# A change to a kernel

A Trainium2 kernel in Tile. Each change is traced through the code before it is run; then its result is given, and at the end why.

## The inputs

From the reference program:

~~~python
kernel_name = 'mk_adaln_ffn_d1_seqx_r4_7b7b92'
~~~

The reference program's inputs, by name, type and shape:

~~~text
x: float32 [8, 256, 1024]
itok_B_3_7: int32 [8]
L0_cond_weight: float32 [8, 1024, 1024]
L0_ffn_base_W: float32 [1024, 1024]
L0_ffn_base_b: float32 [1024]
L0_ffn_router_W: float32 [15, 1024]
L0_ffn_router_b: float32 [15]
L0_ffn_A: float32 [8, 16, 1024]
L0_ffn_B: float32 [8, 1024, 16]
L0_ffn_expert_map: int32 [15]
~~~

## The kernel

This version passes the check below.

~~~python
from contextlib import ExitStack
import concourse.bass as bass
import concourse.tile as tile
from concourse import mybir
from concourse._compat import with_exitstack
from concourse.bass import ds, ts
from concourse.masks import make_identity
F32 = mybir.dt.float32
I32 = mybir.dt.int32
AF = mybir.ActivationFunctionType
ALU = mybir.AluOpType
AX = mybir.AxisListType
SCALING = 32.0 / 16.0
@with_exitstack
def kernel_body(
    ctx: ExitStack,
    tc: tile.TileContext,
    xq: bass.AP,
    xr: bass.AP,
    ids: bass.AP,
    wq: bass.AP,
    bq: bass.AP,
    base_b: bass.AP,
    ar: bass.AP,
    router_b: bass.AP,
    bT: bass.AP,
    emap: bass.AP,
    outq: bass.AP,
):
    nc = tc.nc
    P = 128
    B = ids.shape[1]
    S = 256
    KC = 8
    KH = 4
    OH = 512
    NA = wq.shape[0]
    N = emap.shape[1]
    ER = bT.shape[0]
    E = (N + 1) // 2
    R = ER // E
    GB = 4
    NTT = S // P
    assert ER == P and E == 8 and B % GB == 0
    const = ctx.enter_context(tc.tile_pool(name="const", bufs=1))
    ypool = ctx.enter_context(tc.tile_pool(name="y", bufs=1))
    wpool = ctx.enter_context(tc.tile_pool(name="w", bufs=8))
    dram = ctx.enter_context(
        tc.tile_pool(name="scratch", bufs=1, space=bass.MemoryType.DRAM)
    )
    NS = 4
    left_raw = dram.tile([7, P, NS, 4 * P], F32, name="left_raw")
    left_sum = dram.tile([7, P, NS, 3 * P], F32, name="left_sum")
    ids_sb = const.tile([1, B], I32, name="ids_sb")
    nc.sync.dma_start(ids_sb, ids)
    rb = const.tile([P, N], F32, name="rb")
    nc.scalar.dma_start(rb, router_b.to_broadcast([P, N]))
    em_i = const.tile([P, N], I32, name="em_i")
    nc.scalar.dma_start(em_i, emap.to_broadcast([P, N]))
    bb = const.tile([P, KC], F32, name="bb")
    nc.scalar.dma_start(bb, base_b)
    ys = [
        ypool.tile([P, 2, 2, 2, 2, 2, S], F32, name=f"y{g}") for g in range(B // GB)
    ]
    hwTs = [const.tile([P, 2, 2, S], F32, name=f"hwT{g}") for g in range(B // GB)]
    up = const.tile([P, 3, 2, S], F32, name="up")
    upd = const.tile([P, 3, S], F32, name="upd")
    def project(b, ar_sb, rpool, ps_h, order=(0, 1)):
        y = ys[b // GB]
        th, bi = b % GB // 2, b % 2
        h = rpool.tile([P, NTT, ER], F32, name="h")
        lg = rpool.tile([P, NTT, N], F32, name="lg")
        ph = ps_h.tile([P, NTT, ER + N], F32, name="ph")
        for j in order:
            for k in range(KC):
                nc.tensor.matmul(
                    ph[:, j],
                    lhsT=y[:, k // KH, th, k % KH // 2, bi, k % 2, ts(j, P)],
                    rhs=ar_sb[:, k, :],
                    start=(j == order[0] and k == 0),
                    stop=(k == KC - 1),
                    skip_group_check=True,
                )
        nc.scalar.copy(h, ph[:, :, :ER])
        nc.vector.tensor_add(
            lg, ph[:, :, ER:], rb.unsqueeze(1).to_broadcast([P, NTT, N])
        )
        mx = rpool.tile([P, NTT], F32, name="mx")
        nc.vector.tensor_reduce(mx, lg, AX.X, ALU.max)
        nc.vector.tensor_sub(lg, lg, mx.unsqueeze(2).to_broadcast([P, NTT, N]))
        ex = rpool.tile([P, NTT, N], F32, name="ex")
        nc.scalar.activation(ex, lg, AF.Exp)
        return h, ex
    def weigh(h, ex, route, rpool):
        den = rpool.tile([P, NTT], F32, name="den")
        nc.vector.tensor_reduce(den, ex, AX.X, ALU.add)
        rden = rpool.tile([P, NTT], F32, name="rden")
        nc.vector.reciprocal(rden, den)
        pr = rpool.tile([P, NTT, N], F32, name="pr")
        nc.vector.tensor_mul(pr, ex, rden.unsqueeze(2).to_broadcast([P, NTT, N]))
        top = rpool.tile([P, NTT, 8], F32, name="top")
        rest = rpool.tile([P, NTT, N], F32, name="rest")
        for j in range(NTT):
            nc.vector.max(out=top[:, j, :], in_=pr[:, j, :])
        for j in range(NTT):
            nc.vector.match_replace(
                out=rest[:, j, :],
                in_to_replace=top[:, j, :],
                in_values=pr[:, j, :],
                imm_value=0.0,
            )
        kept = rpool.tile([P, NTT, N], F32, name="kept")
        nc.vector.tensor_sub(kept, pr, rest)
        w = rpool.tile([P, NTT, E], F32, name="w")
        for j in range(NTT):
            kr = rpool.tile([P, E, N], F32, name="kr")
            nc.vector.tensor_mul(
                kr, route, kept[:, j, :].unsqueeze(1).to_broadcast([P, E, N])
            )
            nc.vector.tensor_reduce(w[:, j, :], kr, AX.X, ALU.add)
        hw = rpool.tile([P, NTT, ER], F32, name="hw")
        nc.vector.tensor_mul(
            hw.rearrange("p j (e r) -> p (j e) r", r=R),
            h.rearrange("p j (e r) -> p (j e) r", r=R),
            w.rearrange("p j e -> p (j e)").unsqueeze(2).to_broadcast([P, NTT * E, R]),
        )
        return hw
    def turn(b, hw, ident, ps_t):
        pt = ps_t.tile([P, S], F32, name="pt")
        for j in range(NTT):
            nc.tensor.transpose(pt[:, ts(j, P)], hw[:, j, :], ident)
        nc.scalar.copy(hwTs[b // GB][:, b % GB // 2, b % 2, :], pt)
    with ExitStack() as phase:
        cpool = phase.enter_context(tc.tile_pool(name="c1", bufs=1))
        xpool = phase.enter_context(tc.tile_pool(name="x", bufs=2))
        tpool = phase.enter_context(tc.tile_pool(name="t", bufs=2))
        rpool = phase.enter_context(tc.tile_pool(name="route", bufs=2))
        mpool = phase.enter_context(tc.tile_pool(name="m", bufs=1))
        prep = phase.enter_context(tc.tile_pool(name="prep", bufs=1))
        ps = phase.enter_context(
            tc.tile_pool(name="ps", bufs=2, space=bass.MemoryType.PSUM)
        )
        ps_h = phase.enter_context(
            tc.tile_pool(name="ps_h", bufs=1, space=bass.MemoryType.PSUM)
        )
        ps_t = phase.enter_context(
            tc.tile_pool(name="ps_t", bufs=1, space=bass.MemoryType.PSUM)
        )
        ident = cpool.tile([P, P], F32, name="ident")
        make_identity(nc, ident)
        em_f = cpool.tile([P, N], F32, name="em_f")
        nc.vector.tensor_copy(em_f, em_i)
        route = cpool.tile([P, E, N], F32, name="route")
        for e in range(E):
            nc.vector.tensor_scalar(
                route[:, e, :], em_f, float(e), SCALING, ALU.is_equal, ALU.mult
            )
        ar_sb = cpool.tile([P, KC, ER + N], F32, name="ar_sb")
        def block(acc, left, right, first, k_outer=False):
            order = [(m, k) for m in range(KH) for k in range(KH)]
            if k_outer:
                order.sort(key=lambda mk: mk[1])
            for n, (m, k) in enumerate(order):
                nc.tensor.matmul(
                    acc[:, m // 2, m % 2, :],
                    lhsT=left[:, k, ts(m, P)],
                    rhs=right[:, k, :],
                    start=(first and n == 0),
                    stop=(k == KH - 1),
                    skip_group_check=True,
                )
        spare = prep.tile([P, 28, P], F32, name="spare")
        def prepare_load(n):
            blocks = 12 if n < NS else 16
            nc.sync.dma_start(
                spare[:, :blocks].rearrange("p q o -> p (q o)"),
                bq[n % NS, :, : blocks * P],
            )
        def prepare(n):
            add, sub = nc.vector.tensor_add, nc.vector.tensor_sub
            ls = 3 if n < NS else 4
            raw = spare[:, : 4 * ls].rearrange("p (l q) o -> p l q o", l=ls)
            summed = spare[:, 4 * ls : 7 * ls].rearrange("p (l q) o -> p l q o", l=ls)
            if ls == 4:
                add(raw[:, 2], raw[:, 3], raw[:, 2])
                sub(raw[:, 3], raw[:, 0], raw[:, 3])
                sub(raw[:, 0], raw[:, 2], raw[:, 0])
                sub(raw[:, 1], raw[:, 1], raw[:, 0])
            add(summed[:, :, 0], raw[:, :, 2], raw[:, :, 3])
            sub(summed[:, :, 1], summed[:, :, 0], raw[:, :, 0])
            sub(raw[:, :, 2], raw[:, :, 0], raw[:, :, 2])
            sub(summed[:, :, 2], raw[:, :, 1], summed[:, :, 1])
            lo = 3 if ls == 4 else 0
            for t, u in ((left_raw, raw), (left_sum, summed)):
                nc.sync.dma_start(
                    t[lo : lo + ls, :, n % NS].rearrange("l p f -> p l f"),
                    u.rearrange("p l q o -> p l (q o)"),
                )
        def load(b):
            x = xpool.tile([P, 2, 2, KH, P], F32, name="x")
            q = {}
            def load_x(i, j):
                nc.sync.dma_start(
                    x[:, i, j].rearrange("p k t -> p (k t)"),
                    xq[b, :, ts(2 * i + j, KH * P)],
                )
            def load_w(name, i, parts=1):
                q[name] = wpool.tile([P, KH, OH], F32, name="wt")
                t, w = q[name].rearrange("p k o -> p (k o)"), KH * OH // parts
                for n in range(parts):
                    nc.sync.dma_start(
                        t[:, ts(n, w)],
                        wq[ds(adapter, 1), i, :, ts(n, w)].rearrange("e p f -> p (e f)"),
                    )
            if b == 0:
                load_x(0, 0)
            else:
                nc.sync.dma_start(x.rearrange("p i j k t -> p (i j k t)"), xq[b])
            adapter = nc.sync.value_load(ids_sb[0:1, b : b + 1], min_val=0, max_val=NA - 1)
            if b == 0:
                load_w("a11", 0, 4)
                load_x(1, 0)
                load_w("a12", 1, 4)
                load_x(0, 1)
                load_x(1, 1)
            else:
                load_w("a11", 0)
                load_w("a12", 1)
            load_w("a22", 3)
            load_w("a21", 2)
            return x, q
        def turns(x):
            b11, b12, b21, b22 = x[:, 0, 0], x[:, 0, 1], x[:, 1, 0], x[:, 1, 1]
            t1 = tpool.tile([P, KH, P], F32, name="t1")
            nc.vector.tensor_sub(t1, b12, b11)
            t2 = tpool.tile([P, KH, P], F32, name="t2")
            nc.vector.tensor_sub(t2, b22, t1)
            t4 = tpool.tile([P, KH, P], F32, name="t4")
            nc.vector.tensor_sub(t4, b21, t2)
            nc.vector.tensor_sub(b12, b22, b12)
            return t1, t2, t4
        def first_sum(q):
            q["s1"] = wpool.tile([P, KH, OH], F32, name="wt")
            nc.vector.tensor_add(q["s1"], q["a21"], q["a22"])
        def other_sums(q):
            q["s2"] = wpool.tile([P, KH, OH], F32, name="wt")
            nc.vector.tensor_sub(q["s2"], q["s1"], q["a11"])
            if q is first:
                q["s4"] = wpool.tile([P, KH, OH], F32, name="wt")
                nc.vector.tensor_sub(q["s4"], q["a12"], q["s2"])
                nc.vector.tensor_sub(q["a21"], q["a11"], q["a21"])
            else:
                nc.vector.tensor_sub(q["a21"], q["a11"], q["a21"])
                q["s4"] = wpool.tile([P, KH, OH], F32, name="wt")
                nc.vector.tensor_sub(q["s4"], q["a12"], q["s2"])
        EN = mybir.EngineType
        phase.enter_context(
            tc.manual_schedule(engines={EN.PE, EN.DVE, EN.Activation, EN.SP})
        )
        x, q = load(0)
        first = q
        nc.sync.dma_start(ar_sb.rearrange("p k n -> p (k n)"), ar)
        t1, t2, t4 = turns(x)
        first_sum(q)
        other_sums(q)
        waiting = None
        for b in range(B):
            last = b == B - 1
            def out(oh, th):
                return ys[b // GB][:, oh, b % GB // 2, :, b % 2, :, ts(th, P)]
            b11, b12, b21, b22 = x[:, 0, 0], x[:, 0, 1], x[:, 1, 0], x[:, 1, 1]
            if not last:
                x, nq = load(b + 1)
            if b > 0:
                prepare(b - 1)
            prepare_load(b)
            if b == 1:
                nc.sync.dma_start(up[:, :2].rearrange("p h q o -> p (h q o)"), bT)
            pa = ps.tile([P, 2, 2, P], F32, name="pa")
            pb = ps.tile([P, 2, 2, P], F32, name="pb")
            pc = ps.tile([P, 2, 2, P], F32, name="pc")
            m1 = mpool.tile([P, 2, 2, P], F32, name="m1")
            u2 = mpool.tile([P, 2, 2, P], F32, name="u2")
            m5 = mpool.tile([P, 2, 2, P], F32, name="m5")
            block(pa, q["a11"], b11, True, b == 0)
            nc.scalar.copy(m1, pa)
            if waiting:
                turn(*waiting, ident, ps_t)
            block(pb, q["a12"], b21, True, b == 0)
            nc.vector.tensor_add(out(0, 0), pb, m1)
            if b == 0:
                pd = ps.tile([P, 2, 2, P], F32, name="pb")
                block(pd, q["a22"], t4, True)
                nc.scalar.copy(out(1, 0), pd)
            if not last:
                nt1, nt2, nt4 = turns(x)
            block(pc, q["s1"], t1, True)
            nc.scalar.copy(m5, pc)
            block(pa, q["s2"], t2, False)
            nc.scalar.copy(u2, pa)
            if b > 0:
                h, ex = project(b - 1, ar_sb, rpool, ps_h)
            if not last:
                first_sum(nq)
            if b == 0:
                block(pc, q["s4"], b22, False)
                block(pa, q["a21"], b12, False)
                nc.vector.tensor_add(out(1, 1), pa, m5)
                nc.vector.tensor_add(out(1, 0), pa, out(1, 0))
            else:
                block(pa, q["a21"], b12, False)
                nc.vector.tensor_add(out(1, 1), pa, m5)
                hw = weigh(h, ex, route, rpool)
                waiting = b - 1, hw
                block(pc, q["s4"], b22, False)
                if last:
                    nc.vector.tensor_add(out(0, 1), pc, u2)
                    prepare(b)
                block(pa, q["a22"], t4, False)
                nc.scalar.copy(out(1, 0), pa)
            if not last:
                other_sums(nq)
                q, t1, t2, t4 = nq, nt1, nt2, nt4
                nc.vector.tensor_add(out(0, 1), pc, u2)
            if b == 1:
                nc.vector.tensor_sub(up[:, 2], up[:, 0], up[:, 1])
                nc.vector.tensor_sub(upd, up[:, :, 0], up[:, :, 1])
        turn(*waiting, ident, ps_t)
        h, ex = project(B - 1, ar_sb, rpool, ps_h, (1, 0))
        turn(B - 1, weigh(h, ex, route, rpool), ident, ps_t)
    with ExitStack() as phase:
        tpool = phase.enter_context(tc.tile_pool(name="t2", bufs=1))
        lpool = phase.enter_context(tc.tile_pool(name="l2", bufs=8))
        mpool = phase.enter_context(tc.tile_pool(name="m2", bufs=1))
        qpool = phase.enter_context(tc.tile_pool(name="q2", bufs=6))
        xpool = phase.enter_context(tc.tile_pool(name="x2", bufs=3))
        ps = phase.enter_context(
            tc.tile_pool(name="ps", bufs=2, space=bass.MemoryType.PSUM)
        )
        def block(acc, left, right, first, up=None, hw=None):
            for mi in range(2):
                for k in range(2):
                    nc.tensor.matmul(
                        acc[:, mi, :],
                        lhsT=left[:, 2 * k + mi, :],
                        rhs=right[:, k, :],
                        start=(first and mi == 0 and k == 0),
                        stop=(up is None and k == 1),
                        skip_group_check=True,
                    )
                if up is not None:
                    nc.tensor.matmul(
                        acc[:, mi, :],
                        lhsT=up[:, ts(mi, P)],
                        rhs=hw,
                        start=False,
                        stop=True,
                        skip_group_check=True,
                    )
        def product(left, right, base, into, u=None, hw=None):
            ra = wpool.tile([P, NS, 4 * P], F32, name="wt")
            nc.sync.dma_start(
                ra.rearrange("p s f -> p (s f)"), left_raw[left].rearrange("p s f -> p (s f)")
            )
            su = wpool.tile([P, NS, 3 * P], F32, name="wt")
            nc.sync.dma_start(
                su.rearrange("p s f -> p (s f)"), left_sum[left].rearrange("p s f -> p (s f)")
            )
            a11, a12, s3, a22 = (ra[:, :, ts(n, P)] for n in range(4))
            s1, s2, s4 = (su[:, :, ts(n, P)] for n in range(3))
            b11, b12, b21, b22 = right[:, 0, 0], right[:, 0, 1], right[:, 1, 0], right[:, 1, 1]
            def minus(x, y):
                t = lpool.tile([P, 2, S], F32, name="lt")
                nc.vector.tensor_sub(t, x, y)
                return t
            t1 = minus(b12, b11)
            t2 = minus(b22, t1)
            t3 = minus(b22, b12)
            t4 = minus(b21, t2)
            def take(dst, acc, i, j):
                if base is None:
                    nc.scalar.copy(dst, acc)
                else:
                    nc.vector.tensor_add(dst, acc, base(i, j))
            def term(i, j):
                if u is None:
                    return ()
                if (i, j) == (0, 1):
                    return upd[:, u, :], hw[:, 1, :]
                return up[:, u, i, :], hw[:, j, :]
            pa = ps.tile([P, 2, S], F32, name="pa")
            pb = ps.tile([P, 2, S], F32, name="pb")
            pc = ps.tile([P, 2, S], F32, name="pc")
            c11, c12, c21, c22 = into(0, 0), into(0, 1), into(1, 0), into(1, 1)
            block(pa, a11, b11, True)
            take(c11, pa, 0, 0)
            block(pc, s1, t1, True, *term(1, 1))
            take(c22, pc, 1, 1)
            block(pa, s2, t2, False)
            take(c12, pa, 0, 1)
            block(pb, a12, b21, True, *term(0, 0))
            nc.vector.tensor_add(c11, pb, c11)
            yield 0, 0, c11
            block(pa, s3, t3, False)
            nc.vector.tensor_add(c22, pa, c22)
            yield 1, 1, c22
            block(pc, s4, b22, False, *term(0, 1))
            nc.vector.tensor_add(c12, pc, c12)
            yield 0, 1, c12
            block(pa, a22, t4, False, *term(1, 0))
            take(c21, pa, 1, 0)
            yield 1, 0, c21
        def fresh(i, j):
            return qpool.tile([P, 2, S], F32, name="q")
        for g in range(B // GB):
            y, hw = ys[g], hwTs[g]
            def finish(oh, th, i, j, q):
                n = ((g * 2 + oh) * 2 + th) * 4 + 2 * i + j
                xt = xpool.tile([P, 2, S], F32, name="xt")
                nc.sync.dma_start(xt.rearrange("p m t -> p (m t)"), xr[n])
                for mi in range(2):
                    c = oh * KH + 2 * i + mi
                    nc.vector.scalar_tensor_tensor(
                        q[:, mi], xt[:, mi], bb[:, c : c + 1], q[:, mi], ALU.add, ALU.add
                    )
                nc.sync.dma_start(outq[n], q.rearrange("p m t -> p (m t)"))
            def flat(t):
                return t.rearrange("p i j k o -> p (i j k o)")
            b11, b12, b21, b22 = y[:, 0, 0], y[:, 0, 1], y[:, 1, 0], y[:, 1, 1]
            u = mpool.tile([P, 2, 2, 2, S], F32, name="u")
            v = mpool.tile([P, 2, 2, 2, S], F32, name="v")
            def at(t):
                return lambda i, j: t[:, i, j]
            for _ in product(0, b11, None, at(u)):
                pass
            for r in product(1, b21, at(u), fresh, 0, hw[:, 0]):
                finish(0, 0, *r)
            nc.vector.tensor_sub(flat(b11), flat(b12), flat(b11))
            t2 = tpool.tile([P, 2, 2, 2, S], F32, name="t2")
            nc.vector.tensor_sub(flat(t2), flat(b22), flat(b11))
            for _ in product(3, t2, at(u), at(u)):
                pass
            for _ in product(5, b11, at(u), at(v), 1, hw[:, 1]):
                pass
            for r in product(4, b22, at(v), fresh, 2, hw[:, 1]):
                finish(0, 1, *r)
            nc.vector.tensor_sub(flat(b12), flat(b22), flat(b12))
            for i, j, q in product(6, b12, None, fresh):
                nc.vector.tensor_add(u[:, i, j], u[:, i, j], q)
                nc.vector.tensor_add(q, v[:, i, j], q)
                finish(1, 1, i, j, q)
            nc.vector.tensor_sub(flat(b21), flat(b21), flat(t2))
            for r in product(2, b21, at(u), fresh, 1, hw[:, 0]):
                finish(1, 0, *r)
def kernel(**inputs):
    import numpy as _np
    import concourse.bacc as _bacc
    import concourse.tile as _tile
    from concourse import mybir as _mybir
    from concourse.bass_utils import run_bass_kernel_spmd as _run
    a = {name: _np.asarray(v) for name, v in inputs.items()}
    x = a["x"]
    nb, ns, d = x.shape
    down = a["L0_ffn_A"].reshape(-1, d)
    up = a["L0_ffn_B"].transpose(0, 2, 1).reshape(-1, d)
    both = _np.concatenate([down, a["L0_ffn_router_W"]], axis=0).T
    def quarters(w):
        w = w.reshape(-1, 2, d // 2, 2, d // 256, 128).transpose(0, 1, 3, 5, 4, 2)
        return w.reshape(-1, 4, 128, d // 256 * (d // 2))
    base = a["L0_ffn_base_W"].reshape(2, 2, 2, 128, 2, 2, 2, 128)
    base = base.transpose(6, 2, 7, 0, 4, 1, 5, 3).reshape(4, 128, 4, -1)
    base = base[:, :, [0, 1, 3, 2]]
    laid = {
        "xq": x.reshape(nb, 2, 128, 2, d // 256, 128)
        .transpose(0, 5, 3, 1, 4, 2)
        .reshape(nb, 128, -1),
        "xr": x.reshape(nb // 4, 2, 2, ns, 2, 2, 2, 128)
        .transpose(0, 4, 1, 5, 2, 7, 6, 3)
        .reshape(nb // 4 * 16, 128, -1),
        "ids": a["itok_B_3_7"].reshape(1, nb),
        "wq": quarters(a["L0_cond_weight"]),
        "bq": base.reshape(4, 128, -1),
        "base_b": a["L0_ffn_base_b"].reshape(d // 128, 128).T,
        "ar": both.reshape(d // 128, 128, -1).transpose(1, 0, 2).reshape(128, -1),
        "router_b": a["L0_ffn_router_b"].reshape(1, -1),
        "bT": up,
        "emap": a["L0_ffn_expert_map"].reshape(1, -1),
    }
    nc = _bacc.Bacc("TRN2", target_bir_lowering=False, num_devices=1)
    arrays, args = {}, []
    for name, v in laid.items():
        v = _np.ascontiguousarray(v)
        arrays[f"in_{name}_dram"] = v
        args.append(
            nc.dram_tensor(
                f"in_{name}_dram", v.shape, _mybir.dt.from_np(v.dtype), kind="ExternalInput"
            ).ap()
        )
    shape = laid["xr"].shape
    args.append(nc.dram_tensor("out_0_dram", shape, F32, kind="ExternalOutput").ap())
    with _tile.TileContext(nc) as tc:
        kernel_body(tc, *args)
    r = _run(nc, [arrays], core_ids=[0])
    got = r.results[0]["out_0_dram"]
    got = got.reshape(nb // 4, 2, 2, 2, 2, 128, 2, ns).transpose(0, 2, 4, 7, 1, 3, 6, 5)
    return _np.ascontiguousarray(got).reshape(nb, ns, d)
~~~

## The check

Each version is built for the chip and then run in the instruction-level simulator with its race detector on. The run must end, and the outputs must be finite and agree with the reference within bounds. A version can fail by a data race, a semaphore race, a deadlock, NaN or inf, wrong values, a read of memory that it has not written, or a refusal by the build. The simulator fills memory that was never written with NaN and refuses most reads of bytes that still belong to an earlier tile. Tile gives a tile its slot at its first write; tiles of one tag take their slots in the order in which the code first writes them, while other ready work may be reordered; a deadlock over slots is found when the kernel is built.

## Change 1, to the kernel above

~~~diff
--- before.py
+++ after.py
@@ -337,27 +337,30 @@
         ps = phase.enter_context(
             tc.tile_pool(name="ps", bufs=2, space=bass.MemoryType.PSUM)
         )
+        ps_e = phase.enter_context(
+            tc.tile_pool(name="ps_e", bufs=1, space=bass.MemoryType.PSUM)
+        )
         def block(acc, left, right, first, up=None, hw=None):
             for mi in range(2):
                 for k in range(2):
                     nc.tensor.matmul(
-                        acc[:, mi, :],
+                        acc[mi][:, mi, :],
                         lhsT=left[:, 2 * k + mi, :],
                         rhs=right[:, k, :],
-                        start=(first and mi == 0 and k == 0),
+                        start=(first and k == 0 and (mi == 0 or acc[0] is not acc[1])),
                         stop=(up is None and k == 1),
                         skip_group_check=True,
                     )
                 if up is not None:
                     nc.tensor.matmul(
-                        acc[:, mi, :],
+                        acc[mi][:, mi, :],
                         lhsT=up[:, ts(mi, P)],
                         rhs=hw,
                         start=False,
                         stop=True,
                         skip_group_check=True,
                     )
-        def product(left, right, base, into, u=None, hw=None):
+        def product(left, right, base, into, u=None, hw=None, split=False):
             ra = wpool.tile([P, NS, 4 * P], F32, name="wt")
             nc.sync.dma_start(
                 ra.rearrange("p s f -> p (s f)"), left_raw[left].rearrange("p s f -> p (s f)")
@@ -377,20 +380,28 @@
             t2 = minus(b22, t1)
             t3 = minus(b22, b12)
             t4 = minus(b21, t2)
+            def add(dst, acc, other):
+                if acc[0] is acc[1]:
+                    nc.vector.tensor_add(dst, acc[0], other)
+                else:
+                    for mi in range(2):
+                        nc.vector.tensor_add(dst[:, mi], acc[mi][:, mi], other[:, mi])
             def take(dst, acc, i, j):
                 if base is None:
-                    nc.scalar.copy(dst, acc)
+                    nc.scalar.copy(dst, acc[0])
                 else:
-                    nc.vector.tensor_add(dst, acc, base(i, j))
+                    add(dst, acc, base(i, j))
             def term(i, j):
                 if u is None:
                     return ()
                 if (i, j) == (0, 1):
                     return upd[:, u, :], hw[:, 1, :]
                 return up[:, u, i, :], hw[:, j, :]
-            pa = ps.tile([P, 2, S], F32, name="pa")
-            pb = ps.tile([P, 2, S], F32, name="pb")
-            pc = ps.tile([P, 2, S], F32, name="pc")
+            pa = 2 * [ps.tile([P, 2, S], F32, name="pa")]
+            pb = 2 * [ps.tile([P, 2, S], F32, name="pb")]
+            pc = 2 * [ps.tile([P, 2, S], F32, name="pc")]
+            if split:
+                pa[1] = ps_e.tile([P, 2, S], F32, name="pe")
             c11, c12, c21, c22 = into(0, 0), into(0, 1), into(1, 0), into(1, 1)
             block(pa, a11, b11, True)
             take(c11, pa, 0, 0)
@@ -399,13 +410,13 @@
             block(pa, s2, t2, False)
             take(c12, pa, 0, 1)
             block(pb, a12, b21, True, *term(0, 0))
-            nc.vector.tensor_add(c11, pb, c11)
+            add(c11, pb, c11)
             yield 0, 0, c11
             block(pa, s3, t3, False)
-            nc.vector.tensor_add(c22, pa, c22)
+            add(c22, pa, c22)
             yield 1, 1, c22
             block(pc, s4, b22, False, *term(0, 1))
-            nc.vector.tensor_add(c12, pc, c12)
+            add(c12, pc, c12)
             yield 0, 1, c12
             block(pa, a22, t4, False, *term(1, 0))
             take(c21, pa, 1, 0)
@@ -414,8 +425,10 @@
             return qpool.tile([P, 2, S], F32, name="q")
         for g in range(B // GB):
             y, hw = ys[g], hwTs[g]
-            def finish(oh, th, i, j, q):
-                n = ((g * 2 + oh) * 2 + th) * 4 + 2 * i + j
+            def number(oh, th, i, j):
+                return ((g * 2 + oh) * 2 + th) * 4 + 2 * i + j
+            def residual(oh, th, i, j, q):
+                n = number(oh, th, i, j)
                 xt = xpool.tile([P, 2, S], F32, name="xt")
                 nc.sync.dma_start(xt.rearrange("p m t -> p (m t)"), xr[n])
                 for mi in range(2):
@@ -423,7 +436,12 @@
                     nc.vector.scalar_tensor_tensor(
                         q[:, mi], xt[:, mi], bb[:, c : c + 1], q[:, mi], ALU.add, ALU.add
                     )
+            def store(oh, th, i, j, q):
+                n = number(oh, th, i, j)
                 nc.sync.dma_start(outq[n], q.rearrange("p m t -> p (m t)"))
+            def finish(*r):
+                residual(*r)
+                store(*r)
             def flat(t):
                 return t.rearrange("p i j k o -> p (i j k o)")
             b11, b12, b21, b22 = y[:, 0, 0], y[:, 0, 1], y[:, 1, 0], y[:, 1, 1]
@@ -450,8 +468,15 @@
                 nc.vector.tensor_add(q, v[:, i, j], q)
                 finish(1, 1, i, j, q)
             nc.vector.tensor_sub(flat(b21), flat(b21), flat(t2))
-            for r in product(2, b21, at(u), fresh, 1, hw[:, 0]):
-                finish(1, 0, *r)
+            end = g == B // GB - 1
+            if end:
+                residual(1, 0, 1, 0, u[:, 1, 0])
+            for i, j, q in product(2, b21, at(u), fresh, 1, hw[:, 0], end):
+                if end and (i, j) == (1, 0):
+                    for mi in range(2):
+                        nc.sync.dma_start(outq[number(1, 0, 1, 0), :, ts(mi, S)], q[:, mi])
+                else:
+                    finish(1, 0, i, j, q)
 def kernel(**inputs):
     import numpy as _np
     import concourse.bacc as _bacc
~~~

### Trace

1. The diff by hunk, in order.
 - Phase-two pools: adds `ps_e`, a PSUM pool with `bufs=1`.
 - `block`: `acc` becomes a pair indexed by `mi`, and the `start` expression changes.
 - `product`: gains `split`. A local `add` replaces the plain `tensor_add` calls, and `take` reads `acc[0]` or goes through `add`.
 - Accumulators: `pa`, `pb` and `pc` become two-entry lists. With `split`, `pa[1]` is a tile of tag `pe`.
 - `finish` is divided into `number`, `residual` and `store`.
 - Last product of the last `g`: `residual` runs first on `u[:, 1, 0]`. Quadrant (1, 0) is then stored in two halves of 256 columns.

2. PSUM space. A `[P, 2, S]` F32 tile is 2*256*4 = 2048 bytes, one bank. `ps` holds tags `pa`, `pb`, `pc` with two buffers each, so 6 banks. `ps_e` adds 1, for 7 of 8. Phase one used 6 + 1 + 1 = 8 in pools of its own `ExitStack`, which closes before these open. The phase-two total fits.

3. Does `start` change where there is no split? `2 * [tile]` repeats one object, so `acc[0] is acc[1]` holds and the expression reduces to `first and k == 0 and mi == 0`, the old one. For mi=1, k=0 the bits of columns 256..511 are still clear from the first matmul, so it overwrites, and k=1 adds.

4. Does each split bank get its own clear? With `split`, `block(pa, a11, b11, True)` runs as follows.
 - mi=0, k=0: `start` true into `pa` columns 0..255; k=1 adds.
 - mi=1, k=0: `acc[0] is not acc[1]`, so `start` is true into `pe` columns 256..511; k=1 adds.

 The Trainium skill's PSUM page says that such a matmul clears the bits of its whole bank and then overwrites its own outputs. `pe` is a different bank, so the second clear does not touch the sum in `pa`. The later blocks with s2, s3 and a22 pass `first` false and add to the columns set here. The correction matmul also uses `acc[mi][:, mi, :]`, hence the same columns.

5. Is an unwritten half ever read? In the split case `add` reads `acc[mi][:, mi]` only: `pa` columns 0..255 and `pe` columns 256..511. Columns 256..511 of `pa`, which may hold an earlier tile, and columns 0..255 of `pe` have no reader. The one reader of a whole `acc[0]` under a possible split would be `nc.scalar.copy(dst, acc[0])`, which needs `base is None`; the split call passes `at(u)`. This closes on that argument.

6. Shapes and operands of `add`. `dst` is a `fresh` tile `[P, 2, S]`, `other` is `u[:, i, j]` of shape `[P, 2, S]` or `dst` itself, and the accumulator half is `[P, S]`. All three slices are `[P, 256]`. One VectorE input is in PSUM and one in SBUF, with the output in SBUF as float32. One PSUM input is what the engine allows. The in-place form `add(c22, pa, c22)` uses identical addresses for input and output.

7. Could PE and DVE meet in a bank? After the split, the DVE may read the mi=0 half of `pa` while PE writes `pe`, which is another bank. For the same tile, PE's next block on `pa[0]` is a write after a DVE read of that tile, and Tile tracks it and serialises pairs within a bank. `pe` is first written on the bank of a closed phase-one tile, whose accesses Tile has to release before reuse, as for `ps`. No unguarded pair appears.

8. Is the early residual the same arithmetic? The old `finish(1, 0, 1, 0, q)` added `xt` and `bb[:, c]` with c = 4 + 2 + mi to q = `c21`. The new call adds the same terms to `u[:, 1, 0]` before the product. That value is used once afterwards: `take(c21, pa, 1, 0)` adds `base(1, 0)`, which is `u[:, 1, 0]`. The other quadrants take bases (0,0), (1,1) and (0,1). So the terms enter once, in another order of float32 addition.

9. Is `u[:, 1, 0]` final when `residual` reads it? The loop over `product(6, ...)` does `nc.vector.tensor_add(u[:, i, j], u[:, i, j], q)` for all four quadrants, (1,0) last. The residual comes after that loop, and the tensor dependency orders it. `end` is true only for the last `g`, so no later group inherits the altered `u`.

10. Does the moved `xt` make a slot cycle? `xpool` has 3 buffers under tag `xt`. At the end the order is: four from product 6, one from the early residual, three from product 2. The early `xt` is freed by two DVE operations that need `u` from product 6, which depends on nothing in product 2. The product 2 tiles follow. There is no backward dependency. Total count per group stays at 16.

11. Tags `q`, `pa` and `lt`. `fresh` is still called four times, and the slots go by first write: c11, c22, c12, c21. With the split, c21's two halves are written back to back and the tile is freed after both output DMAs. `pa` keeps one tile per product, and `pe` has one tile in all, so neither gains a waiting slot.

12. The output. For the last (1,0), `outq[number(1, 0, 1, 0), :, ts(mi, S)]` is `[128, 256]`, paired with `q[:, mi]`. The halves cover columns 0..255 and 256..511, the row that the flattened store used to write. Each DMA reads a half that the DVE add wrote, so the dependency is tracked. The `else` branch calls `finish(1, 0, i, j, q)` for the other three, so no quadrant is skipped.

13. Names. `finish(*r)` receives five positional values from `finish(0, 0, *r)` and the other callers, which matches `residual` and `store`. `number` reads `g` at call time in the same iteration. `add` in `product` is separate from the one local to `prepare`.

14. Weighing. The riskiest new access is the accumulation in the second bank through `pe`. It is closed by `start=(first and k == 0 and (mi == 0 or acc[0] is not acc[1]))` together with reads limited to `acc[mi][:, mi]`. The residual folded into `u` is used exactly once. No fault was found; the forecast is a pass.

Verdict before the run: it passes the check (chance of passing: 95 in 100).

### Result

The version passed the check. It also gave the right result on a Trainium2 chip.

## Why change 1 passed

A near version read memory that it had not written, or went out of bounds:

~~~text
RuntimeError: Attempt to read data for psum tensor pe_2858 (id: 84) accessed memory that's potentially conflicting with
  - ph_1853 (line 73, id: 40)
~~~

From that version to this one:

~~~diff
--- before.py
+++ after.py
@@ -348,5 +348,5 @@
                         lhsT=left[:, 2 * k + mi, :],
                         rhs=right[:, k, :],
-                        start=(first and mi == 0 and k == 0),
+                        start=(first and k == 0 and (mi == 0 or acc[0] is not acc[1])),
                         stop=(up is None and k == 1),
                         skip_group_check=True,
~~~

The easiest place to break was the second bank of the split accumulator. For mi=1 the group goes to `pe`, a bank no phase-two matmul has touched before. `start=(first and k == 0 and (mi == 0 or acc[0] is not acc[1]))` gives `pe` its own clear: in `block(pa, a11, b11, True)` the matmul with mi=1, k=0 overwrites columns 256..511, and later blocks add to them. Without the split `acc[0] is acc[1]`, so the second clear stays off and bits of mi=0 survive in the shared bank.

The near version kept `first and mi == 0 and k == 0`. Then only the `pa` bank is cleared; a clear reaches one 2 KiB bank, as the PSUM skill page states, so `pe` kept the bits phase one had set. Its message names `pe_2858` against `ph_1853`: a read of `pe` met bytes of the phase-one tile `ph`. The reading instruction is not named; likely it is the first accumulation into `pe`. By the skill page a matmul without the flag adds wherever the bit is set, so a chip would likely add stale `ph` data (not run).

The trace in hindsight. The forecast was right. Step 4 decided it, by giving each bank its own `start`; the near version's message confirms that this condition is what matters. Step 7's "whose accesses Tile has to release before reuse" rested on the builder's general behaviour; the message shows `pe` did land on the bytes of `ph`, a phase-one tile, and the pass raised no race there. The result also settles the space total of step 2 (7 of 8 banks), the slot order of steps 10 and 11, and the residual moved into `u` in step 8.

To carry over. When one accumulation group is split over two PSUM tiles, check that the first matmul into each bank carries the start flag, and that two groups open at once in the same bank × quadrant still carry it only once.
